# A change to a kernel

A Trainium2 kernel in Tile for eight cores. Each change is traced through the code before it is run; then its result is given, and at the end why.

## The inputs

From the reference program:

~~~python
kernel_name = 'mk_conv_seq_d2_conv_nhwc96_e85510'
~~~

The reference program's inputs, by name, type and shape, before any split over the cores:

~~~text
x: bfloat16 [16, 112, 112, 96]
L0_conv_qkv_w: bfloat16 [96, 288]
L0_conv_qkv_b: bfloat16 [288]
L0_conv_proj_w: bfloat16 [96, 96]
L0_conv_proj_b: bfloat16 [96]
L0_conv_rel_bias: bfloat16 [169, 3]
L0_conv_ln1_g: bfloat16 [96]
L0_conv_ln1_b: bfloat16 [96]
L0_conv_ln2_g: bfloat16 [96]
L0_conv_ln2_b: bfloat16 [96]
L0_conv_fc1_w: bfloat16 [96, 384]
L0_conv_fc1_b: bfloat16 [384]
L0_conv_fc2_w: bfloat16 [384, 96]
L0_conv_fc2_b: bfloat16 [96]
L1_conv_dw_kernel: bfloat16 [3, 3, 1, 96]
L1_conv_dw_bias: bfloat16 [96]
L1_conv_pw_kernel: bfloat16 [1, 1, 96, 96]
L1_conv_pw_bias: bfloat16 [96]
L1_conv_gamma: bfloat16 [96]
L1_conv_beta: bfloat16 [96]
L1_conv_moving_mean: bfloat16 [96]
L1_conv_moving_var: bfloat16 [96]
~~~

## The kernel

This version passes the check below.

~~~python
from contextlib import contextmanager
import ml_dtypes
import numpy as np
from concourse import bass, mybir
from concourse.libnrt import PhysicalAddress, get_dma_mask_from_physical, logical_to_physical_core_id
BF = mybir.dt.bfloat16
F32 = mybir.dt.float32
ALU = mybir.AluOpType
AF = mybir.ActivationFunctionType
AX = mybir.AxisListType
NI = 2
def input_shard_spec():
    return {"x": (("core_a", "core_b", "hbm"), None, None, None)}
class Step:
    def __init__(self, pe, take, after, fn, give=None, free=False, table=None):
        self.pe, self.after, self.fn, self.free, self.table = pe, after, fn, free, table
        self.take = {"b1": take} if isinstance(take, int) and take else (take or {})
        self.give = self.take if give is None else give
class Thread:
    def __init__(self, key, steps, deps, rank):
        self.key, self.steps, self.deps, self.rank = key, steps, deps, rank
        self.pos, self.ready, self.end, self.held = 0, 0.0, 0.0, {}
class Net:
    def __init__(self, tc, ins):
        self.tc, self.nc, self.ins, self.exact = tc, tc.nc, ins, False
        self.redo = False
    def rsqrt(self, out, v, n):
        nc = self.nc
        I32 = mybir.dt.int32
        t = self.sp.tile(n, F32, name=f"rs_t{n[1]}", bufs=2)
        nc.vector.tensor_scalar(t[:].bitcast(I32), v.bitcast(I32), 1, None, op0=ALU.logical_shift_right)
        nc.vector.tensor_scalar(out.bitcast(I32), t[:].bitcast(I32), -1.0, 1597463007.0, op0=ALU.mult, op1=ALU.add)
        for _ in range(2):
            nc.vector.tensor_tensor(t[:], out, out, ALU.mult)
            nc.vector.scalar_tensor_tensor(t[:], t[:], -0.5, v, op0=ALU.mult, op1=ALU.mult)
            nc.vector.scalar_tensor_tensor(out, t[:], 1.5, out, op0=ALU.add, op1=ALU.mult)
    def load_consts(self, wp):
        nc, ins = self.nc, self.ins
        i = {k[3:].replace("conv_", "", 1) if k != "x" else k: v for k, v in ins.items()}
        vec = lambda k: i[k][:].rearrange("(p o) -> p o", o=1)
        row = lambda k: i[k][:].rearrange("(o f) -> o f", o=1)
        q1, q2 = nc.scalar, nc.gpsimd
        def const(name, arr, q):
            d = nc.inline_tensor(np.ascontiguousarray(arr).astype(ml_dtypes.bfloat16), name=name)
            t = wp.tile(list(arr.shape), BF, name=name + "_sb")
            q.dma_start(t[:], d[:])
            return t
        def raw(name, src, shape, q):
            t = wp.tile(shape, BF, name=name + "_raw")
            q.dma_start(t[:], src)
            return t
        bl = wp.tile([97, 3, 97], BF, name="bl")
        nc.vector.memset(bl[:], 0.0)
        nc.vector.memset(bl[96:97, :, 96:97], 1.0)
        g1 = raw("g1", vec("ln1_g"), [96, 1], q1)
        wq = wp.tile([97, 288], BF, name="wq")
        q1.dma_start(wq[0:96, :], i["qkv_w"][:, :])
        q1.dma_start(wq[96:97, :], row("qkv_b"))
        q1.dma_start(bl[0:96, 0, 96:97], vec("ln1_b"))
        self.ident = const("ident_c", np.eye(128), q2)
        order = [(r, c) for c in range(7) for r in range(7)]
        J = np.zeros((49, 64), np.float32)
        for m, (r, c) in enumerate(order):
            J[(6 - r) * 7 + (6 - c), m] = 1.0
        rb = wp.tile([49, 7, 21], BF, name="rb")
        src = i["rel_bias"][:, :]
        for r in range(7):
            a = bass.AP(tensor=src.tensor, offset=r * 39, ap=[[3, 7], [39, 7], [1, 21]])
            (q2 if r % 2 else q1).dma_start(rb[7 * r:7 * r + 7], a)
        jt = const("flip_c", J, q2)
        mk = np.zeros((128, 2, 2, 49), np.float32)
        cg = np.array([c >= 4 for r, c in order])
        rg = np.array([r >= 4 for r, c in order])
        dc = cg[:, None] != cg[None]
        dr = rg[:, None] != rg[None]
        for w in range(2):
            s_ = slice(64 * w, 64 * w + 49)
            for st in range(2):
                for lastp in range(2):
                    m = np.zeros((49, 49), bool)
                    if st:
                        m = m | dr
                    if lastp and w:
                        m = m | dc
                    mk[s_, st, lastp] = np.where(m, -100.0, 0.0)
        mt = const("mask_c", mk, q1)
        self.wproj = wp.tile([97, 96], BF, name="wproj")
        q1.dma_start(self.wproj[0:96, :], i["proj_w"][:, :])
        q1.dma_start(self.wproj[96:97, :], row("proj_b"))
        g2 = raw("g2", vec("ln2_g"), [96, 1], q2)
        w1 = wp.tile([97, 384], BF, name="w1")
        q2.dma_start(w1[0:96, :], i["fc1_w"][:, :])
        q1.dma_start(w1[96:97, :], row("fc1_b"))
        q2.dma_start(bl[0:96, 1, 96:97], vec("ln2_b"))
        self.w2 = wp.tile([128, 3, 96], BF, name="w2")
        q1.dma_start(self.w2[:], i["fc2_w"][:, :].rearrange("(k p) o -> p k o", p=128))
        b2 = raw("b2", vec("fc2_b"), [96, 1], q2)
        bn = {}
        for n, k in enumerate(("L1_conv_gamma", "L1_conv_moving_var", "L1_conv_beta", "L1_conv_moving_mean", "L1_conv_pw_bias")):
            bn[k[8:]] = raw(k, ins[k][:].rearrange("(o f) -> o f", o=1).to_broadcast([97, 96]), [97, 96], (q1, q2)[n % 2])
        pw = raw("pw", ins["L1_conv_pw_kernel"][:, :, :, :].rearrange("a b c o -> (a b c) o"), [96, 96], q1)
        dw = raw("dw", ins["L1_conv_dw_kernel"][:, :, :, :].rearrange("a b o c -> c (a b o)"), [96, 9], q2)
        q1.dma_start(bl[0:96, 2, 96:97], vec("dw_bias"))
        g1f, g2f, gs = (wp.tile([96, 1], F32, name=n) for n in ("g1f", "g2f", "gs"))
        self.b2 = wp.tile([96, 1], F32, name="b2f")
        dwf = wp.tile([96, 9], F32, name="dwf")
        self.wqk = wp.tile([97, 192], BF, name="wqk")
        self.wv = wp.tile([97, 3, 33], BF, name="wv")
        self.w1 = wp.tile([97, 384], BF, name="w1e")
        self.tab = [wp.tile([128, 3, 8, 49], BF, name=f"tab{st}") for st in range(2)]
        rbh = wp.tile([49, 3, 64], BF, name="rbh")
        inv = wp.tile([97, 96], F32, name="inv")
        pwi = wp.tile([96, 96], F32, name="pwi")
        br = wp.tile([97, 96], F32, name="br")
        self.wt = wp.tile([97, 9, 96], BF, name="wt")
        V = nc.vector
        def prep_qkv():
            V.tensor_copy(g1f[:], g1[:])
            V.tensor_scalar_mul(gs[:], g1f[:], float(32 ** -0.5))
            p = self.bank()
            nc.tensor.matmul(p[0:97, 0:288], lhsT=bl[:, 0, :], rhs=wq[:], start=True, stop=True)
            V.tensor_scalar_mul(self.wqk[0:96, 0:96], wq[0:96, 0:96], gs[:])
            V.tensor_scalar_mul(self.wqk[0:96, 96:192], wq[0:96, 96:192], g1f[:])
            V.tensor_scalar_mul(self.wqk[96:97, 0:96], p[96:97, 0:96], float(32 ** -0.5))
            V.tensor_copy(self.wqk[96:97, 96:192], p[96:97, 96:192])
            V.memset(self.wv[:], 0.0)
            V.memset(self.wv[96:97, :, 32:33], 1.0)
            V.tensor_scalar_mul(self.wv[0:96, :, 0:32], wq[0:96, 192:288].rearrange("p (h d) -> p h d", h=3), g1f[:])
            V.tensor_copy(self.wv[96:97, :, 0:32], p[96:97, 192:288].rearrange("p (h d) -> p h d", h=3))
        def prep_tab(h):
            if h == 0:
                V.memset(rbh[:], 0.0)
                V.tensor_copy(rbh[:, :, 0:49].rearrange("p h (c r) -> p h c r", c=7), rb[:].rearrange("p r (c h) -> p h c r", h=3))
            p = self.bank()
            for w in range(2):
                o = p[64 * w:64 * w + 64, 0:49]
                if self.exact:
                    nc.tensor.matmul(o, lhsT=rbh[:, h, :], rhs=jt[:, 0:49], start=True, stop=True)
                else:
                    nc.tensor.matmul(o, lhsT=jt[:], rhs=rbh[:, h, 0:49], start=True, stop=True)
            for st in range(2):
                V.tensor_tensor(
                    self.tab[st][:, h, 0:7, :], p[:, 0:49].rearrange("p (o m) -> p o m", o=1).to_broadcast([128, 7, 49]),
                    mt[:, st, 0:1, :].to_broadcast([128, 7, 49]), ALU.add)
                V.tensor_tensor(self.tab[st][:, h, 7, :], p[:, 0:49], mt[:, st, 1, :], ALU.add)
        def prep_mlp():
            V.tensor_copy(g2f[:], g2[:])
            V.tensor_copy(self.b2[:], b2[:])
            p = self.bank()
            nc.tensor.matmul(p[0:97, 0:384], lhsT=bl[:, 1, :], rhs=w1[:], start=True, stop=True)
            V.tensor_scalar_mul(self.w1[0:96, :], w1[0:96, :], g2f[:])
            V.tensor_copy(self.w1[96:97, :], p[96:97, 0:384])
        def prep_conv():
            V.tensor_copy(dwf[:], dw[:])
            V.tensor_scalar_add(br[:], bn["moving_var"][:], 1e-3)
            self.rsqrt(inv[:], br[:], [97, 96])
            V.tensor_tensor(inv[:], inv[:], bn["gamma"][:], ALU.mult)
            V.tensor_tensor(pwi[:], pw[:], inv[0:96, :], ALU.mult)
        def prep_conv2():
            V.memset(self.wt[:], 0.0)
            for t in range(9):
                V.tensor_scalar_mul(self.wt[0:96, t, :], pwi[:], dwf[:, t:t + 1])
            p = self.bank()
            nc.tensor.matmul(p[0:97, 0:96], lhsT=bl[0:96, 2, :], rhs=pw[:], start=True, stop=True)
            s = slice(96, 97)
            V.tensor_tensor(br[s], p[s, 0:96], bn["pw_bias"][s], ALU.add)
            V.tensor_tensor(br[s], br[s], bn["moving_mean"][s], ALU.subtract)
            V.tensor_tensor(br[s], br[s], inv[s], ALU.mult)
            V.tensor_tensor(self.wt[s, 4, :], br[s], bn["beta"][s], ALU.add)
        st = lambda f, d, b=1: Step(250 if b else 0, b, [("DVE", d)], f)
        self.prep_tab = prep_tab
        return dict(qkv=[st(prep_qkv, 1300)], tab=[st(lambda h=h: prep_tab(h), 1150) for h in range(3)],
                    mlp=[st(prep_mlp, 900)], conv=[st(prep_conv, 2300, 0), st(prep_conv2, 2600)])
    def alloc(self, wp):
        nc = self.nc
        self.xnT = [wp.tile([97, 16, 64], BF, name=f"xnT{k}") for k in range(2)]
        self.OT = [wp.tile([97, 7, 112], BF, name=f"OT{k}") for k in range(2)]
        self.yT = [wp.tile([97, 784], BF, name=f"yT{k}") for k in range(4)]
        self.PT = [wp.tile([128, 1192], BF, name=f"PT{k}") for k in range(3)]
        self.zT = [wp.tile([97, 9, 114, 16], BF, name=f"zT{k}") for k in range(NI)]
        self.mhalf = wp.tile([128, 1], F32, name="mhalf")
        nc.gpsimd.memset(self.mhalf[:], -0.5)
        self.recs = wp.tile([128, 16 * NI, 24], F32, name="recs")
        self.ones = nc.inline_tensor(np.ones((1, 1824)).astype(ml_dtypes.bfloat16), name="ones_c")
        P = nc.gpsimd
        for k in range(2):
            P.memset(self.xnT[k][0:96, :, 49:64], 0.0)
            nc.sync.dma_start(self.xnT[k][96:97].rearrange("p q m -> p (q m)"), self.ones[0:1, 0:1024])
        for k in range(3):
            P.memset(self.PT[k][:, 1176:1192], 1.0)
        for t in self.OT:
            nc.sync.dma_start(t[96:97].rearrange("p c m -> p (c m)"), self.ones[0:1, 0:784])
        for t in self.yT:
            nc.sync.dma_start(t[96:97], self.ones[0:1, 0:784])
    def zinit_steps(self, z):
        nc = self.nc
        def pads():
            nc.gpsimd.memset(z[0:96, :, 0, :], 0.0)
            nc.gpsimd.memset(z[0:96, :, 113, :], 0.0)
            nc.gpsimd.memset(z[0:96, 5, :, 0:1], 0.0)
            nc.gpsimd.memset(z[0:96, 4, :, 15:16], 0.0)
            nc.sync.dma_start(z[96:97].rearrange("p t r q -> p t (r q)"),
                              self.ones[0:1, :].rearrange("p (o n) -> p o n", o=1).to_broadcast([1, 9, 1824]))
        return [Step(0, 0, [("Pool", 1200)], pads)]
    def begin(self, ni, early):
        self.sts = [dict(b=b, s=s) for b in range(ni) for s in [0, 15] + list(range(1, 15))]
        for st in self.sts[:early]:
            self.load_x(st)
    def load_x(self, st):
        b, s = st["b"], st["s"]
        eng = self.nc.sync
        X = st["X"] = self.sp.tile([112, 7, 96], BF, name="X", bufs=10)
        base = b * 112 * 112 * 96
        src = self.ins["x"][:, :, :, :].tensor
        def run(tok, parts, w=7):
            return bass.AP(tensor=src, offset=base + tok * 96, ap=[[672, parts], [96, w], [1, 96]])
        def fix(p0, row0, rows):
            eng.dma_start(X[p0:p0 + 16 * rows - 15:16, 4:7, :],
                          bass.AP(tensor=src, offset=base + row0 * 112 * 96, ap=[[112 * 96, rows], [96, 3], [1, 96]]))
        if s < 15:
            eng.dma_start(X[:], run((7 * s + 3) * 112 + 3, 112))
            fix(15, 7 * s + 3, 7)
        else:
            t0 = 108 * 112 + 3
            eng.dma_start(X[0:63], run(t0, 63))
            eng.dma_start(X[63:64, 0:4, :], run(t0 + 63 * 7, 1, 4))
            eng.dma_start(X[64:112], run(3, 48))
            fix(15, 108, 4)
            fix(79, 0, 3)
    def ln_steps(self, sts, src, dst):
        nc, sp = self.nc, self.sp
        sc = {}
        N = 7 * len(sts)
        def stats(k, c0, c1):
            if k == 0 and c0 == 0:
                sc["st"] = sp.tile([112, N, 6], F32, name="st", bufs=3)
            for c in range(c0, c1):
                nc.vector.bn_stats(sc["st"][:, 7 * k + c, :], sts[k][src][:, c, :])
        def fin1():
            me, m2e, mo, m2o = (sc["st"][:, :, k] for k in (1, 2, 4, 5))
            t = sc["t"] = sp.tile([112, 5, N], F32, name="sc", bufs=3)
            d, mean, var, dd, m2 = (t[:, k, :] for k in range(5))
            nc.vector.tensor_tensor(d, me, mo, ALU.subtract)
            nc.vector.tensor_tensor(mean, me, mo, ALU.add)
            nc.vector.tensor_tensor(m2, m2e, m2o, ALU.add)
            nc.vector.scalar_tensor_tensor(dd, d, 0.25, d, op0=ALU.mult, op1=ALU.mult)
            nc.vector.tensor_scalar_mul(mean, mean, 0.5)
            nc.vector.tensor_scalar(m2, m2, 1.0 / 96, 1e-4, op0=ALU.mult, op1=ALU.add)
            nc.vector.tensor_tensor(var, m2, dd, ALU.add)
        bcast = lambda a: a.rearrange("p (c o) -> p c o", o=1).to_broadcast([112, 7, 96])
        def sub(k):
            out = sts[k][dst] = sp.tile([112, 7, 96], BF, name=dst, bufs=6)
            nc.gpsimd.tensor_tensor(out[:], sts[k][src][:], bcast(sc["t"][:, 1, 7 * k:7 * k + 7]), ALU.subtract)
        def mul(k):
            out = sts[k][dst]
            nc.gpsimd.tensor_tensor(out[:], out[:], bcast(sc["t"][:, 4, 7 * k:7 * k + 7]), ALU.mult)
        def rstd(k):
            ks = slice(7 * k, 7 * k + 7)
            nc.gpsimd.tensor_tensor(sc["t"][:, 4, ks], sc["t"][:, 2, ks], self.mhalf[0:112].to_broadcast([112, 7]), ALU.pow)
        K = range(len(sts))
        return [Step(0, 0, [("DVE", 170 * (b - a))], lambda k=k, a=a, b=b: stats(k, a, b), free=True)
                for k in K for a, b in ((0, 2), (2, 4), (4, 7))] + [
            Step(0, 0, [("DVE", 900)], fin1)] + [
            Step(0, 0, [("Pool", c)], lambda k=k, f=f: f(k), free=True) for k in K for f, c in ((rstd, 1470), (sub, 1270), (mul, 1270))]
    def evac(self, eng, out, in_):
        if eng == "Act":
            self.nc.scalar.copy(out, in_)
        else:
            self.nc.vector.tensor_copy(out, in_)
    def bank(self):
        return self.ps.tile([128, 512], F32, name="b1")
    def bankb(self):
        return self.ps.tile([128, 1024], BF, name="b1")
    def front_steps(self, st):
        nc, sp = self.nc, self.sp
        mm, tr = nc.tensor.matmul, nc.tensor.transpose
        xnT = self.xnT[st["n"] % 2]
        def xt(e):
            p = self.bankb()
            for c in range(7):
                tr(p[0:96, 112 * c:112 * c + 112], st["xn"][:, c, :], self.ident[0:112, 0:112])
            self.evac(e, xnT[0:96, :, 0:49].rearrange("p q m -> p m q"),
                      p[0:96, 0:784].rearrange("p (m q) -> p m q", q=16))
        def qk(e, w, hf):
            key = "qk"[w]
            if key not in st:
                st[key] = sp.tile([96, 16, 49], BF, name=key + "T", bufs=4)
            p = self.bank()
            mm(p[0:96, 0:392], lhsT=self.wqk[:, 96 * w:96 * w + 96],
               rhs=xnT[:, 8 * hf:8 * hf + 8, 0:49], start=True, stop=True)
            self.evac(e, st[key][:, 8 * hf:8 * hf + 8, :],
                      p[0:96, 0:392].rearrange("p (q m) -> p q m", m=49))
        def v(e, w):
            if w == 0:
                st["v"] = sp.tile([128, 8, 99], BF, name="V", bufs=4)
            p = self.bank()
            for i in range(4):
                q0 = 8 * w + 2 * i
                mm(p[:, 99 * i:99 * i + 99], lhsT=xnT[:, q0:q0 + 2, :], rhs=self.wv[:], start=True, stop=True)
            self.evac(e, st["v"][:, 4 * w:4 * w + 4], p[:, 0:396].rearrange("p (i m) -> p i m", i=4))
        return [Step(460, 1, {"Act": 710, "DVE": 890}, xt)] + [
            Step(205, 1, {"Act": 380, "DVE": 475}, lambda e, w=w, h=h: qk(e, w, h), free=True)
            for h in range(2) for w in range(2)] + [
            Step(210, 1, {"Act": 385, "DVE": 480}, lambda e: v(e, 0), free=True),
            Step(210, 1, {"Act": 385, "DVE": 480}, lambda e: v(e, 1))]
    def score_steps(self, st):
        nc = self.nc
        mm = nc.tensor.matmul
        kw = dict(stop=True, skip_group_check=True)
        tab = self.tab[1 if st["s"] == 15 else 0]
        P = st["pt"] = self.PT[st["n"] % 3]
        S = []
        def qk():
            for h in range(3):
                S.append(self.bank())
                mm(S[h][:, 0:392], lhsT=self.ident[:], rhs=tab[:, h], start=True, **kw)
            for u in range(8):
                for j in range(2):
                    for h in range(3):
                        r = slice(32 * h, 32 * h + 32)
                        mm(S[h][64 * j:64 * j + 49, 49 * u:49 * u + 49], lhsT=st["k"][r, 2 * u + j, :],
                           rhs=st["q"][r, 2 * u + j, :], start=False, **kw)
        def ex(h):
            nc.scalar.activation(P[:, 392 * h:392 * h + 392], S[h][:, 0:392], AF.Exp)
        return [Step(950, 3, [], qk, give={})] + [
            Step(0, 0, [("Act", 380)], lambda h=h: ex(h), give={"b1": 1}, free=h < 2, table="E") for h in range(3)]
    def exact_score_steps(self, st):
        nc, sp = self.nc, self.sp
        mm, tr = nc.tensor.matmul, nc.tensor.transpose
        kw = dict(stop=True, skip_group_check=True)
        tab = self.tab[1 if st["s"] == 15 else 0]
        S, nm, loc = [], [], {}
        def qk():
            loc["P"] = sp.tile([128, 3, 8, 64], BF, name="P")
            nc.gpsimd.memset(loc["P"][:], 0.0)
            for h in range(3):
                S.append(self.bank())
                mm(S[h][:, 0:392], lhsT=self.ident[:], rhs=tab[:, h], start=True, **kw)
            for pr in range(8):
                for w in range(2):
                    for h in range(3):
                        r = slice(32 * h, 32 * h + 32)
                        mm(S[h][64 * w:64 * w + 49, 49 * pr:49 * pr + 49], lhsT=st["q"][r, pr + 8 * w, :],
                           rhs=st["k"][r, pr + 8 * w, :], start=False, **kw)
            nm.append(sp.tile([128, 3, 8], BF, name="nm"))
        def mx(h):
            nc.vector.tensor_reduce(nm[0][:, h, :], S[h][:, 0:392].rearrange("p (w m) -> p w m", m=49),
                                    axis=AX.X, op=ALU.max, negate=True)
        def ex(h):
            mm(S[h][:, 0:392], lhsT=self.ident[:],
               rhs=nm[0][:, h, :].rearrange("p (w o) -> p w o", o=1).to_broadcast([128, 8, 49]), start=False, **kw)
            nc.scalar.activation(loc["P"][:, h, :, 0:49], S[h][:, 0:392].rearrange("p (w m) -> p w m", m=49), AF.Exp)
        def pt(h):
            if h == 0:
                st["pt"] = sp.tile([128, 12, 128], BF, name="PT", bufs=3)
            p = self.bankb()
            for i in range(4):
                tr(p[:, 128 * i:128 * i + 128], loc["P"][:, h, 2 * i:2 * i + 2, :], self.ident[:])
            self.evac("DVE", st["pt"][:, 4 * h:4 * h + 4, :], p[:, 0:512].rearrange("p (u m) -> p u m", u=4))
        H = range(3)
        def first():
            qk()
            for h in H:
                mx(h)
        return ([Step(1300, 3, [("DVE", 1420)], first, give={})]
                + [Step(200, 0, [("Act", 380)], lambda h=h: ex(h), give={"b1": 1}, free=h < 2, table="E") for h in H]
                + [Step(260, 1, [("DVE", 340)], lambda h=h: pt(h), free=h < 2) for h in H])
    def out_steps(self, st):
        nc, sp = self.nc, self.sp
        mm, tr = nc.tensor.matmul, nc.tensor.transpose
        kw = dict(stop=True, skip_group_check=True)
        loc = {}
        def av():
            PT, V = st["pt"], st["v"]
            ops = loc["ops"] = [self.bank(), self.bank()]
            for u in range(8):
                for h in range(3):
                    for j in range(2):
                        k = slice(64 * j, 64 * j + 49)
                        w, i = divmod(u, 4)
                        if self.exact:
                            pt = PT[k, 4 * h + i, 64 * w:64 * w + 64]
                        else:
                            pt = PT[k, 392 * h + 49 * u:392 * h + 49 * u + 64]
                        mm(ops[j][64 * w:64 * w + 64, 99 * i + 33 * h:99 * i + 33 * h + 33], lhsT=pt,
                           rhs=V[k, u, 33 * h:33 * h + 33], start=True, **kw)
            O = loc["O"] = sp.tile([128, 4, 2, 3, 32], BF, name="O")
            for j in range(2):
                v = ops[j][:, 0:396].rearrange("p (i h d) -> p i h d", i=4, h=3)
                rv = self.recs[:, st["n"], 12 * j:12 * j + 12].rearrange("p (i h o) -> p i h o", i=4, h=3)
                nc.vector.reciprocal(rv, v[:, :, :, 32:33])
                nc.vector.tensor_tensor(O[:, :, j], v[:, :, :, 0:32], rv.to_broadcast([128, 4, 3, 32]), ALU.mult)
        OT = self.OT[st["n"] % 2]
        def ot(e):
            p = self.bankb()
            for pr in range(8):
                tr(p[0:96, 128 * pr:128 * pr + 128], loc["O"][:, pr // 2, pr % 2], self.ident[:])
            pv = p[0:96, :].rearrange("p (a w m) -> p a w m", a=8, w=2)
            ov = OT[0:96].rearrange("p c (r w a) -> p a w (c r)", w=2, a=8)
            for w in range(2):
                self.evac(e, ov[:, :, w].rearrange("p a m -> p m a"), pv[:, :, w, 0:49].rearrange("p a m -> p m a"))
        def proj(c0, c1):
            if c0 == 0:
                st["r1"] = sp.tile([112, 7, 96], BF, name="r1", bufs=7)
            p = self.bank()
            for c in range(c0, c1):
                mm(p[0:112, 96 * (c - c0):96 * (c - c0) + 96], lhsT=OT[:, c, :], rhs=self.wproj[:], start=True, stop=True)
            nc.vector.tensor_tensor(st["r1"][:, c0:c1, :], st["X"][:, c0:c1, :],
                                    p[0:112, 0:96 * (c1 - c0)].rearrange("p (c d) -> p c d", d=96), ALU.add)
        return [Step(700, 2, [("DVE", 1400)], av), Step(530, 1, {"Act": 760, "DVE": 950}, ot),
                Step(220, 1, [("DVE", 470)], lambda: proj(0, 4), free=True),
                Step(160, 1, [("DVE", 370)], lambda: proj(4, 7))]
    HALF = ((0, 4), (4, 7))
    def yt_steps(self, st):
        def yt(e):
            p = self.bankb()
            for c in range(7):
                self.nc.tensor.transpose(p[0:96, 112 * c:112 * c + 112], st["yn"][:, c, :], self.ident[0:112, 0:112])
            self.evac(e, self.yT[st["n"] % 4][0:96, :], p[0:96, 0:784])
        return [Step(460, 1, {"Act": 710, "DVE": 475}, yt)]
    def mlp_steps(self, st):
        nc, sp = self.nc, self.sp
        mm = nc.tensor.matmul
        yT = self.yT[st["n"] % 4]
        zT = self.zT[st["b"]]
        s = st["s"]
        g = {}
        kw = dict(skip_group_check=True)
        def fc1(k, c0, c1):
            if c0 == 0:
                g[k] = sp.tile([128, 784], BF, name=f"g{k}")
            cs = slice(112 * c0, 112 * c1)
            p = self.bank()
            mm(p[:, 0:112 * (c1 - c0)], lhsT=self.w1[:, 128 * k:128 * k + 128], rhs=yT[:, cs], start=True, stop=True)
            nc.scalar.activation(g[k][:, cs], p[:, 0:112 * (c1 - c0)], AF.Gelu_apprx_tanh)
        def fc2(e, c0, c1):
            n = 112 * (c1 - c0)
            cs = slice(112 * c0, 112 * c1)
            p = self.bank()
            for c in range(c0, c1):
                mm(p[0:96, 112 * (c - c0):112 * (c - c0) + 112], lhsT=st["r1"][:, c, :],
                   rhs=self.ident[0:112, 0:112], start=c == c0, stop=False, **kw)
            for k in range(3):
                mm(p[0:96, 0:n], lhsT=self.w2[:, k, :], rhs=g[k][:, cs], start=False, stop=k == 2, **kw)
            pv = p[0:96, 0:n].rearrange("p (c r q) -> p c r q", r=7, q=16)
            rows = [(0, 7, 7 * s + 4)] if s < 15 else [(0, 4, 109), (4, 7, 1)]
            for a, b, row in rows:
                rr = slice(row, row + b - a)
                def relu(o, i):
                    if e == "Act":
                        nc.scalar.activation(o, i, AF.Relu, bias=self.b2[:])
                    else:
                        nc.vector.tensor_scalar(o, i, self.b2[:], 0.0, op0=ALU.add, op1=ALU.max)
                if c0 == 0:
                    relu(zT[0:96, 0:4, rr, :], pv[:, :, a:b, :])
                    nc.gpsimd.tensor_copy(zT[0:96, 5, rr, 1:16], zT[0:96, 3, rr, 0:15])
                else:
                    relu(zT[0:96, 6:9, rr, 1:16], pv[:, :, a:b, 0:15])
                    relu(zT[0:96, 6:9, rr, 0:1], pv[:, :, a:b, 15:16])
                    nc.gpsimd.tensor_copy(zT[0:96, 4, rr, 0:15], zT[0:96, 6, rr, 1:16])
        return [Step(w, 1, [("Act", a)], lambda k=k, h=h: fc1(k, *h), free=(k, w) != (2, 175), table="G")
                for h, w, a in zip(self.HALF, (230, 175), (430, 335)) for k in range(3)] + [
            Step(950, 1, {"Act": 520, "DVE": 600}, lambda e: fc2(e, 0, 4), free=True),
            Step(700, 1, {"Act": 580, "DVE": 620}, lambda e: fc2(e, 4, 7))]
    def conv_steps(self, b, g, begin, end):
        nc = self.nc
        mm = nc.tensor.matmul
        zT = self.zT[b]
        loc = {}
        def cj(j, e=None):
            j0, j1 = (0, 4) if j < 4 else (4, 7)
            if j == 0:
                loc["o"] = begin(b, g)
            if j == j0:
                loc["p"] = self.psc.tile([128, 512], F32, name="cv")
            o = loc["p"][:, 96 * (j - j0):96 * (j - j0) + 96]
            for t in range(9):
                dy, dx = divmod(t, 3)
                mm(o, lhsT=zT[:, (j + dx - 4) % 9, 8 * g + dy:8 * g + dy + 8, :], rhs=self.wt[:, t, :],
                   start=t == 0, stop=t == 8)
            if j == j1 - 1:
                self.evac(e, loc["o"][:, j0:j1, :],
                          loc["p"][:, 0:96 * (j1 - j0)].rearrange("p (c d) -> p c d", d=96))
            if j == 6:
                end(b, g)
        costs = {3: {"Act": 390, "DVE": 470}, 6: {"Act": 300, "DVE": 370}}
        return [Step(450, {"cv": 1} if j in (0, 4) else 0, costs.get(j, []),
                     (lambda e, j=j: cj(j, e)) if j in costs else (lambda j=j: cj(j)),
                     give={"cv": 1} if j in costs else {}, free=True) for j in range(7)]
    def schedule(self, threads, phases, rank0):
        HOP = 200.0
        eng = {"PE": 0.0, "Act": 0.0, "DVE": 0.0, "Pool": 0.0}
        slots = {"b1": [0.0] * 7, "cv": [0.0]}
        nxt = dict.fromkeys(slots, 0)
        done = {}
        live = list(threads)
        phases = [list(p) for p in phases]
        while live:
            best = None
            for t in live:
                if t.pos == 0 and not all(d in done for d in t.deps):
                    continue
                st = t.steps[t.pos]
                if (st.table or t.key[0] == "score" and t.pos == 0) and t.key not in phases[0]:
                    continue
                r = t.ready
                if t.pos == 0:
                    r = max([r] + [done[d] for d in t.deps if d[0] != "~"])
                start = max(eng["PE"], r)
                for n, c in st.take.items():
                    start = max([start] + [slots[n][(nxt[n] + k) % len(slots[n])] for k in range(c)])
                if start == float("inf"):
                    continue
                if isinstance(st.after, dict):
                    start = max(start, min(eng[n] for n in st.after) - st.pe - 1500)
                elif st.after:
                    start = max(start, eng[st.after[0][0]] - st.pe - 1500)
                k = (start, t.rank, t.pos)
                if best is None or k < best[0]:
                    best = (k, t, st)
            assert best is not None, [(t.key, t.pos) for t in live][:20]
            (start, _, _), t, st = best
            e = start
            if st.pe:
                e = start + st.pe
                eng["PE"] = e
            after = st.after
            if isinstance(after, dict):
                n = min(after, key=lambda n: max(e + HOP, eng[n]) + after[n])
                after = [(n, after[n])]
                st.fn(n)
            else:
                st.fn()
            for n, c in after:
                e = max(e + HOP, eng[n]) + c
                eng[n] = e
            for n, c in st.take.items():
                for _ in range(c):
                    i = nxt[n] % len(slots[n])
                    slots[n][i] = float("inf")
                    t.held.setdefault(n, []).append(i)
                    nxt[n] += 1
            for n, c in st.give.items():
                for _ in range(c):
                    slots[n][t.held[n].pop(0)] = e + HOP
            t.end = max(t.end, e + HOP)
            if not st.free:
                t.ready = t.end
            if st.table:
                t.pending = getattr(t, "pending", sum(1 for x in t.steps if x.table)) - 1
                if not t.pending:
                    phases[0].remove(t.key)
                    if not phases[0]:
                        phases.pop(0)
                        eng["Act"] += 1300
            t.pos += 1
            if t.pos == len(t.steps):
                live.remove(t)
                done[t.key] = t.end
                done[("~",) + t.key] = t.end
        self.estimate = eng
    def run(self, begin, end, ni, prep):
        sts = self.sts
        N = len(sts)
        th = []
        nop = [Step(0, 0, [], lambda: None)]
        def add(name, n, steps, deps, order, lag):
            d = [x for x in deps if x[1] >= 0] + [("~",) + x for x in order if x[1] >= 0]
            th.append(Thread((name, n), steps, d, n + lag))
        for k, (name, d) in enumerate((("qkv", []), ("tab", []), ("mlp", [("~", "front", 1)]), ("conv", [("~", "front", 2)]))):
            th.append(Thread(("w" + name, 0), prep.get(name, nop), d, (-2.6, -1.5, 0.4, 0.45)[k]))
        for n, st in enumerate(sts):
            st["n"] = n
            add("load", n, nop if "X" in st else [Step(0, 0, [], lambda st=st: self.load_x(st))], [], [("out", n - 10)], -8)
            add("front", n, self.front_steps(st), [("ln", n // 2), ("wqkv", 0)], [("front", n - 2), ("out", n - 4)], -1)
            sc = self.exact_score_steps if self.exact else self.score_steps
            add("score", n, sc(st), [("front", n), ("wtab", 0)], [("score", n - 1), ("out", n - 3)], 0)
            add("out", n, self.out_steps(st), [("score", n)] , [("out", n - 2), ("mlp", n - 7)], 0.5)
            add("yt", n, self.yt_steps(st), [("ln2", n // 2)] , [("mlp", n - 4)], 1)
            add("mlp", n, self.mlp_steps(st), [("yt", n), ("wmlp", 0)], [("mlp", n - 2)], 1.5)
        for p in range(N // 2):
            a, b = 2 * p, 2 * p + 1
            th.append(Thread(("ln", p), self.ln_steps(sts[a:b + 1], "X", "xn"), [("load", a), ("load", b)] + (
                [("~", "front", a - 6), ("~", "front", b - 6)] if a >= 6 else []), a - 2.5))
            th.append(Thread(("ln2", p), self.ln_steps(sts[a:b + 1], "r1", "yn"), [("out", a), ("out", b)] + (
                [("~", "yt", a - 6), ("~", "yt", b - 6)] if a >= 6 else []), a + 0.7))
        prev = None
        for b in range(ni):
            th.append(Thread(("zinit", b), nop if self.redo else self.zinit_steps(self.zT[b]), [("~", "mlp", 10)] if b else [("~", "score", 1)] , 4 if not b else 14))
            for g in range(14):
                s = next(s for s in range(15) if (7 * s + 10 if s < 14 else 112) >= min(8 * g + 9, 112))
                n = b * 16 + 1 + s
                deps = [("mlp", max(n, b * 16 + 1)), ("mlp", b * 16), ("mlp", b * 16 + 1), ("zinit", b), ("wconv", 0)] + ([("~",) + prev] if prev else [])
                prev = ("conv", b * 14 + g)
                th.append(Thread(prev, self.conv_steps(b, g, begin, end), deps, n + (7 if n < 16 * ni - 10 else 3)))
        E = [[("score", n), ("score", n + 1)] for n in range(0, N, 2)]
        G = [[("mlp", n), ("mlp", n + 1)] for n in range(0, N, 2)]
        phases = [E[0]]
        for k in range(N // 2):
            phases += ([E[k + 1]] if k + 1 < N // 2 else []) + [G[k]]
        self.schedule(th, phases, 0)
    def check(self, cp):
        nc = self.nc
        a = cp.tile([128, 32 * NI * 12], F32, name="chk")
        ok = cp.tile([128, 1], F32, name="ok")
        r = self.recs[:].rearrange("p n k -> p (n k)")
        a = a[:, 0:NI * 384]
        nc.vector.tensor_scalar(a, r, 1e-30, None, op0=ALU.is_ge)
        nc.vector.scalar_tensor_tensor(a, r, 1e30, a, op0=ALU.is_le, op1=ALU.mult)
        nc.vector.tensor_reduce(ok[:], a, axis=AX.X, op=ALU.min)
        return ok
@contextmanager
def pools(net):
    tc = net.tc
    with (
        tc.sbuf_pool(name="wp", bufs=1) as net.wp,
        tc.sbuf_pool(name="sp", bufs=2) as net.sp,
        tc.sbuf_pool(name="cp", bufs=1) as net.cp,
        tc.tile_pool(name="ps", bufs=7, space=bass.MemoryType.PSUM) as net.ps,
        tc.tile_pool(name="psc", bufs=1, space=bass.MemoryType.PSUM) as net.psc,
    ):
        yield
def ordered(tc):
    E = mybir.EngineType
    return tc.manual_schedule(engines={E.PE, E.Activation, E.DVE, E.Pool})
def dev_kernel(tc, ins, outs):
    nc = tc.nc
    out = outs[0]
    net = Net(tc, ins)
    cur = {}
    def begin(b, g):
        cur[0] = net.cp.tile([128, 7, 96], BF, name="co", bufs=2)
        return cur[0]
    def end(b, g):
        nc.sync.dma_start(out[b, 8 * g:8 * g + 8].rearrange("r (q j) c -> (r q) j c", j=7), cur[0][:])
    with pools(net):
        net.begin(NI, 2)
        prep = net.load_consts(net.wp)
        net.alloc(net.wp)
        if globals().get("EXACT"):
            net.exact = True
        with ordered(tc):
            net.run(begin, end, NI, prep)
        if not net.exact:
            net.check(net.cp)
PIECES = [(b, g, g + 2) for b in range(2) for g in range(0, 14, 2)][:-1] + [(1, 12, 13), (1, 13, 14)]
def kernel(tc, ins, outs):
    nc = tc.nc
    out = outs[0]
    net = Net(tc, ins)
    E = mybir.EngineType
    GROUPS = [list(range(8))]
    stage = [nc.dram_tensor(f"stage{k}", [7, g1 - g0, 128, 672], BF) for k, (b, g0, g1) in enumerate(PIECES)]
    staged = [t[:] for t in stage]
    pid = nc.sync.partition_id()
    def send(cc, k, co):
        for arm in tc.SwitchCoreId([E.Pool]):
            rank = arm.logical % 8
            tgt = logical_to_physical_core_id(arm.logical - rank, arm.node_id_4)
            pa = PhysicalAddress.from_phys(tgt)
            if not rank and not k:
                cc.wait_entry_barrier(synchronizes=staged)
            if rank:
                cc.remote_dma(
                    stage[k][rank - 1].rearrange("g p f -> p g f"), co[:], remote_sem=cc.sems[k], pid=pa.pnc,
                    routing_id=pa.rid, dma_engine_mask=get_dma_mask_from_physical(arm.pa.phys, tgt))
            if rank == 0:
                total = 0
                for r in range(1, 8):
                    src = logical_to_physical_core_id(arm.logical + r, arm.node_id_4)
                    total += bin(get_dma_mask_from_physical(src, tgt)).count("1")
                cc.wait_inc(cc.sems[k], total, acquire=[staged[k]])
    def rows(r, k):
        b, g0, g1 = PIECES[k]
        return out[2 * r + b, 8 * g0:8 * g1].rearrange("(g r) (q j) c -> g (r q) (j c)", r=8, j=7)
    def store(k, co):
        with tc.If(pid == 0):
            if co is not None:
                nc.sync.dma_start(rows(0, k).rearrange("g p f -> p g f"), co)
            if k:
                for r in range(1, 8):
                    nc.sync.dma_start(rows(r, k - 1), stage[k - 1][r - 1])
    def compute(cc, prep):
        cur = {}
        piece = lambda b, g: next(k for k, (bb, g0, g1) in enumerate(PIECES) if bb == b and g0 <= g < g1)
        def begin(b, g):
            g0 = PIECES[piece(b, g)][1]
            if g == g0:
                cur[0] = net.cp.tile([128, 2, 672], BF, name="co", bufs=4)
            return cur[0][:, g - g0, :].rearrange("p (j c) -> p j c", j=7)
        def end(b, g):
            k = piece(b, g)
            _, g0, g1 = PIECES[k]
            if g == g1 - 1:
                send(cc, k, cur[0][:, 0:g1 - g0, :])
                store(k, cur[0][:, 0:g1 - g0, :])
        with ordered(tc):
            net.run(begin, end, NI, prep)
        store(len(PIECES), None)
    with pools(net):
        every = net.cp.tile([128, 8, 1], F32, name="every")
        with tc.collective(replica_groups=GROUPS, shared_outs=staged + [every[:]], sems=len(PIECES) + 1) as cc:
            net.begin(NI, 2)
            prep = net.load_consts(net.wp)
            net.alloc(net.wp)
            compute(cc, prep)
            ok = net.check(net.cp)
            inc = cc.remote_dma_broadcast_einops(every[:], ok[:], remote_sem=cc.sems[-1], repeat="R p f -> S p R f")
            cc.wait_inc(cc.sems[-1], inc, acquire=[every[:]])
        one = net.cp.tile([128, 1], F32, name="one")
        nc.vector.memset(one[:], 1.0)
        p = net.bank()
        nc.tensor.matmul(p[0:1, 0:8], lhsT=one[:], rhs=every[:].rearrange("p r f -> p (r f)"), start=True, stop=True)
        tot = net.cp.tile([1, 1], F32, name="tot")
        bad = net.cp.tile([1, 1], mybir.dt.int32, name="bad")
        nc.vector.tensor_reduce(tot[:], p[0:1, 0:8], axis=AX.X, op=ALU.add)
        nc.vector.tensor_scalar(bad[:], tot[:], 1023.5, None, op0=ALU.is_lt)
        flag = nc.values_load(bad[0:1, 0:1], min_val=0, max_val=1)
        with tc.If(flag != 0):
            net.exact = net.redo = True
            net.begin(NI, 0)
            with tc.collective(replica_groups=GROUPS, shared_outs=staged, sems=len(PIECES)) as cc:
                compute(cc, dict(tab=prep["tab"]))
~~~

## The check

Each version is built for the chip and then run in the instruction-level simulator with its race detector on. The run must end, and the outputs must be finite and agree with the reference within bounds. A version can fail by a data race, a semaphore race, a deadlock, NaN or inf, wrong values, a read of memory that it has not written, or a refusal by the build. The simulator fills memory that was never written with NaN and refuses most reads of bytes that still belong to an earlier tile. Tile gives a tile its slot at its first write; tiles of one tag take their slots in the order in which the code first writes them, while other ready work may be reordered; a deadlock over slots is found when the kernel is built. The race detector takes semaphore waits and drains, with what follows from them, as order. Queue order serves between TensorE's matmuls and transposes, except in the row-tile case below; on another engine it does not order a compute instruction's write after an earlier compute instruction's read, whatever the distance. It also counts as data races, when nothing orders them, two engines on one PSUM bank and 32-partition quadrant, reads included; two matmuls from different row tiles of one tiling mode into one bank and quadrant; and two Pool instructions in which different Q7 cores both read or both write the same 16 partitions, the cores being counted from each operand's start partition. A wait on an engine's compute instruction covers its earlier compute instructions. Most reads of SBUF or PSUM bytes last written under another tensor's name are refused, padding included.

## Change 1, to the kernel above

~~~diff
--- before.py
+++ after.py
@@ -592,7 +592,7 @@
                 n = b * 16 + 1 + s
                 deps = [("mlp", max(n, b * 16 + 1)), ("mlp", b * 16), ("mlp", b * 16 + 1), ("zinit", b), ("wconv", 0)] + ([("~",) + prev] if prev else [])
                 prev = ("conv", b * 14 + g)
-                th.append(Thread(prev, self.conv_steps(b, g, begin, end), deps, n + (7 if n < 16 * ni - 10 else 3)))
+                th.append(Thread(prev, self.conv_steps(b, g, begin, end), deps, n + (9 if n < 16 * ni - 10 else 5)))
         E = [[("score", n), ("score", n + 1)] for n in range(0, N, 2)]
         G = [[("mlp", n), ("mlp", n + 1)] for n in range(0, N, 2)]
         phases = [E[0]]
~~~

### Trace

1. The diff has one hunk, in `Net.run`. The last `Thread` argument for the conv threads goes from `n + 7` / `n + 3` to `n + 9` / `n + 5`. `Thread` stores it as `rank`. No tile, shape, index, semaphore or PSUM tag is edited; the order in which `schedule` calls step functions can move, and under `ordered(tc)` that order reaches PE, Activation, DVE and Pool.

2. Where is rank read? Only in `k = (start, t.rank, t.pos)`. Start time comes first, so rank decides equal starts. Ties are common, since `start = max(eng["PE"], r)` equals `eng["PE"]` for every ready thread. A conv step now loses ties against threads up to two stripes later. For image 0, g=0: s=0 gives 10 >= 9, so n=1 and the rank goes 8 to 10. For g=13: 8g+9 is capped at 112, s=14 is chosen, n=15, rank 22 to 24. For image 1, g=13: n=31, and 31 < 22 is false, so rank 34 becomes 36.

3. Can a conv now be emitted before its inputs? The gate `all(d in done for d in t.deps)` is independent of rank: `("mlp", n)`, the two first stripes, `zinit` and `wconv` must be finished. Group g=1 needs padded rows 8 to 17; stripe s=1 covers 11 to 17, and s=0 (n=b*16) covers 4 to 10. Rows 1 to 3 come from s=15 (n=b*16+1). These are named dependencies.

4. Do the unnamed middle stripes hold? Group g=6, image 0 needs rows 48 to 57. `7 * s + 10 >= 57` first gives s=7, n=8; s=6 (n=7) is also read, yet only `mlp` 8 is named. Stripe 7 is in the earlier G phase, so its fc1 steps are already emitted. Its second fc2 has the same PE cost, engines and slot demand as stripe 8's second fc2, an earlier `ready`, and rank 8.5 against 9.5. It is therefore chosen first. For odd n both stripes share a phase, and the lower index again wins equal starts, with its `yt` chain earlier. Conv rank appears in none of these comparisons; a later conv makes the read safer.

5. Could later convs meet overwritten data? `self.zT` has `NI` = 2 tiles, one per image, and each stripe writes its own `rr` rows once. In the fallback, the first run's convs are all emitted before it, and Tile tracks the WAR edge. The delayed read has no later writer within a run.

6. Does the PSUM order change into a deadlock? The scheduler models `cv` with one slot and `b1` with seven. A conv takes `cv` at j=0 and gives it at j=3, takes it again at j=4 and gives it at j=6. Chain dependency `("~",) + prev` keeps two groups from interleaving. 7 + 1 banks are the eight available. `b1` is held across steps only by score, whose later `ex` steps take no slot and remain in the current phase, so the `assert best is not None` has no new route.

7. Could SBUF tags starve? `co` with `bufs=4` is first written in conv order, which the chain preserves: pieces 0 to 14 and sends in the same order. Other rings are gated: X by `out n-10`, r1 by `mlp n-7`, xn by `front a-6`, q/k/v by `out n-4`, yn by `yt a-6`, g and O by n-2. No gate names a conv, so delaying conv holds none of them. The `st` and `sc` rings (3 each) are shared by `ln` and `ln2`; their ranks, a-2.5 and a+0.7, are untouched, and the shifts in the clock they see are small.

8. Does the cross-core protocol alter? Each core runs the same Python order. At piece 0 rank 0's arm still calls `wait_entry_barrier`; rank 0 waits on `cc.sems[k]` per piece, while the arms of ranks 1 to 7 have no `wait_inc` on it. Stores at piece k read `stage[k - 1]`, acquired by the previous `send`. The order of k is the chain order.

9. Does the tail finish? Convs end last, with rank 36, and no thread depends on a conv except the next. When the other threads are exhausted, convs are the only candidates and drain.

10. Values do not change: the same matmuls accumulate in the same t order; only the Act/DVE choice for evacuation may vary, both plain copies to bf16. The riskiest access is conv reading stripe n-1 without a named dependency, closed by the ranking of `mlp` threads under `k = (start, t.rank, t.pos)`. The forecast is a pass; a small residue remains for an unprinted scheduler interaction with the `st`/`sc` rings.

Verdict before the run: it passes the check (chance of passing: 90 in 100).

### Result

The version passed the check.

## Why change 1 passed

A near version deadlocked:

~~~text
concourse.bass_interp.DeadlockException: Deadlock detected!
Tile X_3695 (needed by I-3696, InstDMACopy from kernel.py::221) is waiting for a slot of tag 'X' (without tag= or offset=, a tile's tag is its name) of pool 'sp' (bufs=10); all of that tag's slots are held by X_1201, X_1269, X_1889, X_2046, X_254, X_257, X_2940, X_3005, X_790, X_876.
Tile sc_3099 (needed by I-3100, InstTensorTensor from kernel.py::243) is waiting for a slot of tag 'sc' (without tag= or offset=, a tile's tag is its name) of pool 'sp' (bufs=3); all of that tag's slots are held by sc_1428, sc_1543, sc_3036.
[cut]
~~~

From that version to this one:

~~~diff
--- before.py
+++ after.py
@@ -593,5 +593,5 @@
                 deps = [("mlp", max(n, b * 16 + 1)), ("mlp", b * 16), ("mlp", b * 16 + 1), ("zinit", b), ("wconv", 0)] + ([("~",) + prev] if prev else [])
                 prev = ("conv", b * 14 + g)
-                th.append(Thread(prev, self.conv_steps(b, g, begin, end), deps, n + (5 if n < 16 * ni - 10 else 4)))
+                th.append(Thread(prev, self.conv_steps(b, g, begin, end), deps, n + (9 if n < 16 * ni - 10 else 5)))
         E = [[("score", n), ("score", n + 1)] for n in range(0, N, 2)]
         G = [[("mlp", n), ("mlp", n + 1)] for n in range(0, N, 2)]
~~~

The edit is safe only through the emission order it yields. The place closest to breaking is the `sc` ring: `sp.tile([112, 5, N], F32, name="sc", bufs=3)` serves both `ln` and `ln2`. The gates `front a-6` and `yt a-6` each allow three open threads of their own kind, so up to six may share the three slots. A tile is first written in `fin1` on DVE and last read by the Pool `mul` steps. `start` for a Pool step follows `eng["Pool"]`, so a backlog can push those steps behind another thread's `fin1`. Under `ordered(tc)` a fourth first write emitted ahead of the last readers of all three held tiles stalls DVE, and it waits for ever if those readers, or Pool instructions ahead of them, need work queued behind it.

The near version shows it: `sc_3099` finds `sc_1428`, `sc_1543` and `sc_3036` holding all three slots. The waiting `X_3695` is likely a consequence, since loads are gated by `("out", n - 10)`. The two versions differ only in conv ranks, 5/4 against 9/5. Conv names neither tag, but its rank decides equal starts and so moves the modelled engine clocks.

The larger offsets make conv yield, and the order built here never needs a fourth `sc` slot at a fatal point; 7/3 also passes. Which step moved is not shown by a run. The deciding rules are the slot rule of the check and the message; no printed line bounds the ring to three open tiles.

On a chip. No chip run of this version is shown, and a pass in the simulator leaves that open.

The trace in hindsight. Step 7 came to the deciding ring but closed it with a guess: "the shifts in the clock they see are small". The near version, changed in that same rank line, deadlocked with `sc` full, so a change to that line alone can be fatal.

Step 2 overstates the ties: after `max(eng["PE"], r)`, `start` is still raised by the slots in `st.take` and by the `- st.pe - 1500` terms, so not every ready thread starts at `eng["PE"]`.

Step 10 has a false detail: "only the Act/DVE choice for evacuation may vary, both plain copies to bf16". `fc2` also picks its engine, and runs `activation` with `AF.Relu` or `tensor_scalar` with add and max. It also names the unnamed conv stripe as the riskiest access, where the near run points to slots.

Step 8's "rank 0 waits on `cc.sems[k]` per piece" is false of the engine: `wait_inc` itself holds none, and accesses to `staged[k]` wait.

The pass settles the doubt about `st` and `sc` for ranks 9/5 alone.

To carry over. When a rank or priority changes in a list scheduler that fixes engine order, check every slot ring whose gates admit more open tiles than it has slots, here `sc` with three slots shared by two kinds of thread, by following the emitted order of first writes and last reads, even if the moved thread never touches that tag.
